# A change to a kernel

A Trainium2 kernel in raw Bass. Each change is traced through the code before it is run; then its result is given, and at the end why.

## The inputs

The reference program's inputs, by name, type and shape:

~~~text
L0_attn_x: float32 [8, 256, 128]
L0_attn_Wqkv: float32 [128, 384]
L0_attn_bqkv: float32 [384]
L0_attn_Wout: float32 [128, 128]
L0_attn_bout: float32 [128]
L0_ffn_gate_w: float32 [128, 16]
L0_ffn_gate_b: float32 [16]
L0_ffn_shared_wg: float32 [128, 64]
L0_ffn_shared_wu: float32 [128, 64]
L0_ffn_shared_wd: float32 [64, 128]
L0_ffn_experts_wg: float32 [16, 128, 64]
L0_ffn_experts_wu: float32 [16, 128, 64]
L0_ffn_experts_wd: float32 [16, 64, 128]
~~~

## The kernel

This version passes the check below. Parts that the changes do not touch are left out, as marked.

~~~python
import numpy as np
import concourse.bass as bass
from concourse import mybir
from contextlib import ExitStack
B, T, C, H, D = 8, 256, 128, 16, 8
E, I, TOPK = 16, 64, 2
P = 128
GB = 2
G = B // GB
GT = GB * T
NTB = GT // P
NT = G * NTB
SB = T // P
NQ = 4
QB = H // NQ
NBLK = B * QB
LEAD = 4
NX = E + 1
PRODUCTS = ((0, 0), (1, 0), (2, 0), (0, 1), (1, 1), (0, 2))
RUNS = (((0, 3, 0), (3, 2, 0), (5, 1, 0)), ((0, 3, 0), (3, 2, 1), (5, 1, 2)))
WRITES = sum(len(runs) for runs in RUNS)
TERMS = len(PRODUCTS)
PARTS = 3
KROWS = TERMS * D
MROW = 2 * KROWS
MROWS = 2 * PARTS
KALL = MROW + MROWS
SCALE = float(D) ** -0.5
EPS = 1e-5
QT = 4
QUADS = 12
TILES = QT * QUADS
SLOTS = TILES * P
RING = 3
ZERO = 387
OUTS = 3
FIRST, LAST = -LEAD, NBLK + 1
FIRST_SHARED, FIRST_SPARSE = 0, 46
XRING = 7
XW = C + 1
PICKED = 8
SCRATCH_ORDER = ((0, 2), (1, 0), (0, 1), (1, 1), (0, 0), (1, 2))
SPLIT_STAGES = 5
PART_STAGES = (1, 3, 4)
SPLIT_BLOCK = {
    (1, 0, 0): -3, (1, 1, 0): -2, (1, 0, 1): 2, (1, 1, 1): 2,
    (2, 0, 0): 5, (2, 1, 0): 5, (2, 0, 1): 10, (2, 1, 1): 10,
    (3, 0, 0): 14, (3, 1, 0): 15, (3, 0, 1): 17, (3, 1, 1): 18,
}
RESIDUAL_BLOCK = {11: 0, 12: 1, 13: 2, 16: 3}
SCRATCH_BLOCK = {2: -1, 3: 4, 4: 7, 5: 12, 6: 16, 7: 19}
ROUTE_STAGES = 12
PLACE_STAGES = 7
ROUTE_STEP = -14
PLACE_STEP = -5
SORTED_LEAD, STORED_LAG = 5, 12
SCATTER_BLOCK = -1
SCATTERS = 4
GATHER_BLOCK = 20
GATHERS = 4
BETWEEN = 4
GATHER_TILES = tuple(range(NT - NTB, NT)) + tuple(range(NT - NTB))
def gather_order():
    order = []
    for n in range(NT + BETWEEN):
        if n < NT:
            order.append((n, 0))
        if n >= BETWEEN:
            order.append((n - BETWEEN, 1))
    return order
def sparse_step(j):
    return FIRST_SPARSE + (5 * j) // 2
def plan():
    at = {}
    def put(kind, n, blk, i):
        at.setdefault((blk, i), []).append((kind, n))
    put("RANK", 0, (PLACE_STEP - 2) // 4, (PLACE_STEP - 2) % 4)
    for g in range(G):
        step = 4 * FIRST_SHARED + 4 * g
        put("U", g, step // 4, step % 4)
        put("H", g, (step + 3) // 4, (step + 3) % 4)
    for h in range(2 * B):
        put("M", h, (8 * h - 6) // 4, (8 * h - 6) % 4)
    for g, blk in ((1, 0), (2, 8), (3, 16)):
        put("V", g, blk, 3)
    for g, blk in ((1, -4), (2, 2), (3, 12)):
        put("Q0", g, blk, 0)
        put("Q1", g, blk, 2)
        put("K0", g, blk + 1, 0)
        put("K1", g, blk + 1, 2)
    for j in range(QUADS):
        step = sparse_step(j)
        for kind, late in (("T", 0), ("U", 2), ("H", 7), ("D", 10)):
            put(kind, G + j, (step + late) // 4, (step + late) % 4)
    for b in range(B):
        blk = QB * (b + 1)
        put("T1", b, blk + 1, 0)
        if b < B - 1:
            put("T2", b, blk + 1, 2)
        if (b < B - 2 and b % GB == 1) or b == B - 2:
            put("O1", b, blk + 2, 1)
    return at
PROLOGUE = (("X", 0), ("Q0", 0), ("Q1", 0), ("K0", 0), ("K1", 0), ("X", 1), ("X", 2), ("X", 3), ("GATE", 0),
            ("V", 0))
EPILOGUE = (("T2", B - 1), ("O1", B - 1))
PLAN = plan()
def items(blk, i):
    return PLAN.get((blk, i), [])
def items_before(blk, i):
    return PLAN.get((blk - 1, NQ - 1) if i == 0 else (blk, i - 1), [])
def steps():
    return [(blk, i) for blk in range(FIRST, LAST + 1) for i in range(NQ)]
def ring_uses():
    listed = list(PROLOGUE) + [what for at in steps() for what in items(*at)] + list(EPILOGUE)
    return {what: k for k, what in enumerate(listed)}
def last_projection(b):
    return b - 1 if b % GB == 0 else b - 2
def projected_tiles(b):
    first = 0 if b < B - 2 else SB * (b % GB)
    return first, SB * (b % GB + 1)
def layer_kernel(nc, x, wqk, wv, bias, wout, bout, gate_w, gate_b, wgu, wd,
                 cos, sin, ident, identb, iota, steps128, earlier, before, tileno, kones, out):
    f32, bf16, u32, i32 = mybir.dt.float32, mybir.dt.bfloat16, mybir.dt.uint32, mybir.dt.int32
    ALU = mybir.AluOpType
    ACT = mybir.ActivationFunctionType
    AX = mybir.AxisListType
    F_USE = ring_uses()
    q_dram = nc.dram_tensor("q_parts", [B, 4, NQ, KROWS, T], bf16).ap()
    k_dram = nc.dram_tensor("k_parts", [B, 4, NQ, KROWS, T], bf16).ap()
    xs_dram = nc.dram_tensor("x_sorted", [SLOTS, XW], f32).ap()
    ys_dram = nc.dram_tensor("y_sorted", [SLOTS, C], f32).ap()
    ctx = ExitStack()
    with ctx:
        def sb(name, shape, dt=f32):
            return ctx.enter_context(nc.sbuf_tensor(name, shape, dt))
        def ps(name):
            return ctx.enter_context(nc.psum_tensor(name, [P, 512], f32))
        def sem(name):
            return ctx.enter_context(nc.semaphore(name))
# ... lines 140 to 143 left out
        ones_sb = sb("ones_sb", [P, P], bf16)
# ... lines 145 to 148 left out
        bias_sb = sb("bias_sb", [P, 5])
        bout_sb = sb("bout_sb", [P, C])
        gateb_sb = sb("gateb_sb", [1, NT, E])
        one_row = sb("one_row", [1, P])
# ... lines 153 to 160 left out
        veps, std, rstd = sb("veps", [P, G, NTB]), sb("std", [P, G, NTB]), sb("rstd", [P, G, NTB])
        shift = sb("shift", [P, G, NTB])
        xw = sb("xw", [P, G, NTB, XW])
        resid = sb("resid", [P, G, NTB, C])
        xT = sb("xT", [P, G, GT])
        rope = sb("rope", [P, 2, 2, GT])
        rest = sb("rest", [P, 2, GT])
        parts = sb("parts", [P, 2, PARTS, GT], bf16)
        q_hat = sb("q_hat", [P, 2, H // 2, T], bf16)
# ... lines 170 to 186 left out
        mask = sb("mask", [P, NT + 1, E], bf16)
# ... lines 188 to 195 left out
        slot_of = sb("slot_of", [P, NT, TOPK], u32)
        xs = sb("xs", [P, XRING, QT, XW])
# ... lines 198 to 205 left out
        PV, F = ps("PV"), [ps("Fa"), ps("Fb"), ps("Fc")]
# ... lines 207 to 209 left out
        consts_ready, ys_zeroed, hat_zeroed, vx_const, wd_zeroed = (sem(s) for s in (
            "consts_ready", "ys_zeroed", "hat_zeroed", "vx_const", "wd_zeroed"))
        xs_zeroed = sem("xs_zeroed")
        stats_ready, std_ready, shift_ready, xn_ready = (sem(s) for s in (
            "stats_ready", "std_ready", "shift_ready", "xn_ready"))
        bout_added, shared_halved = sem("bout_added"), sem("shared_halved")
        rope_added, rest_ready = sem("rope_added"), sem("rest_ready")
        parts_done = [sem("parts_done0"), sem("parts_done1")]
        scratch_done = [sem("scratch_done0"), sem("scratch_done1")]
        hat_ld = [sem(f"hat_ld{i}") for i in range(4)]
# ... lines 220 to 226 left out
        xs_ld = [sem(f"xs_ld{j}") for j in range(XRING)]
        th_ready, th_scaled, hid_weighed = sem("th_ready"), sem("th_scaled"), sem("hid_weighed")
        ys_done = [sem(f"ys_done{k}") for k in range(OUTS)]
        first_added = [sem(f"first_added{k}") for k in range(PICKED)]
        both_added = [sem(f"both_added{g}") for g in range(G)]
        out_done = sem("out_done")
        dve_step, pool_step = sem("dve_step"), sem("pool_step")
        block = ctx.enter_context(nc.Block())
        def bank_of(key):
            return F[F_USE[key] % RING]
        def filled(engine, key):
            engine.wait_ge(f_ready[F_USE[key] % RING], F_USE[key] // RING + 1)
        def emptied(engine, key):
            engine.wait_ge(f_read[F_USE[key] % RING], F_USE[key] // RING + 1)
        def scratch_run(b, w, run):
            g, slot = b // GB, b % GB
            cols = slice(slot * T, (slot + 1) * T)
            dram, (first, count, part) = (q_dram, k_dram)[w], RUNS[w][run]
            src = parts[:, w, part:part + count, cols] if w == 0 else \
                parts[:, w, part:part + 1, cols].broadcast_to([P, count, T])
            return dram[b].rearrange("a j k t -> (a j) k t").rearrange(
                "a (d x) t -> (a d) x t", x=TERMS)[:, first:first + count, :], src
        def hat_rows(h, w, r):
            b, half = h // 2, h % 2
            slot = b % 2
            rows, pairs = slice(KROWS * r, KROWS * (r + 1)), slice(NQ * half, NQ * (half + 1))
            hat = q_hat[rows, slot, pairs, :] if w == 0 else k_hat[rows, slot, pairs, r, :]
            return hat, (q_dram, k_dram)[w][b, 2 * half + r].rearrange("j k t -> k j t")
        def split_stage(engine, queue, stage, w, g, slot):
            cols = slice(slot * T, (slot + 1) * T)
            whole, left, part = rope[:, w, 0, cols], rest[:, w, cols], [parts[:, w, k, cols] for k in range(PARTS)]
            if stage == 0:
                return engine.tensor_tensor(whole, whole, rope[:, w, 1, cols], ALU.add)
            if stage == 1:
                if g:
                    queue.wait_ge(scratch_done[slot], 16 * WRITES * g)
                return engine.tensor_scalar(part[0], whole, 1.0, 1.0, ALU.mult, ALU.mult)
            if stage == 2:
                return engine.tensor_tensor(left, whole, part[0], ALU.subtract)
            if stage == 3:
                return engine.tensor_scalar(part[1], left, 1.0, 1.0, ALU.mult, ALU.mult)
            return engine.tensor_tensor(part[2], left, part[1], ALU.subtract)
        @block.sync
        def _(sp):
# ... lines 271 to 286 left out
            def scratch(b):
                g, slot = b // GB, b % GB
                if b:
                    sp.wait_ge(parts_done[slot], 2 * PARTS * (g + 1))
                for at, (w, run) in enumerate(SCRATCH_ORDER):
                    if b or w == 0:
                        if not b:
                            sp.wait_ge(parts_done[0], at + 1)
                        dram, parted = scratch_run(b, w, run)
                        sp.dma_start(dram, parted).then_inc(scratch_done[slot], 16)
            def load_hats(h):
                sp.wait_ge(scratch_done[(h // 2) % 2], 16 * WRITES * (h // 4 + 1))
                if h < 4:
                    sp.wait_ge(hat_zeroed, 2)
                else:
                    sp.wait_ge(s2_ready, 2 * NQ * (h - 3))
                for r in range(2):
                    for w in range(1 if h < 2 else 2):
                        hat, dram = hat_rows(h, w, r)
                        sp.dma_start(hat, dram).then_inc(hat_ld[h % 4], 16)
            def load_max(h):
                emptied(sp, ("M", h))
                if h >= 4:
                    sp.wait_ge(s2_ready, 2 * NQ * (h - 3))
                half = h % 2
                sp.dma_start(q_hat[MROW:KALL, (h // 2) % 2, NQ * half:NQ * (half + 1), :],
                             mT[0:MROWS * NQ, h % 2, :]).then_inc(max_ld[h % 4], 16)
# ... lines 314 to 322 left out
            def store_sorted(j):
                rows = ys_dram.rearrange("(j i p) c -> j p i c", i=QT, p=P)
                emptied(sp, ("D", G + j))
                sp.dma_start(rows[j], ys[:, j % OUTS]).then_inc(ys_done[j % OUTS], 16)
# ... lines 327 to 344 left out
                        store_sorted(j)
                if (4 * blk + i + 5) % 8 == 0 and 0 <= 4 * blk + i + 5 < 16 * B:
                    load_max((4 * blk + i + 5) // 8)
            for g in range(G - 1):
                sp.wait_ge(both_added[g], 16 * NTB)
                sp.dma_start(out[g], resid[:, g]).then_inc(out_done, 16)
            last = resid[:, G - 1]
            for s in range(GB):
                emptied(sp, ("O1", GB * (G - 1) + s))
                sp.dma_start(out[G - 1][:, SB * s:SB * (s + 1), :], last[:, SB * s:SB * (s + 1), :]).then_inc(out_done, 16)
            sp.wait_ge(out_done, 16 * (G + 1))
        @block.tensor
        def _(pe):
            owners = {}
            def take(key):
                if F_USE[key] >= RING:
                    pe.wait_ge(f_read[F_USE[key] % RING], F_USE[key] // RING)
                return bank_of(key)
            def give(key, last):
                last.then_inc(f_ready[F_USE[key] % RING], 1)
# ... lines 365 to 513 left out
                                            start=(r == 0 and s == 0), stop=(r == 1 and s == SB - 1))
                if s == SB - 1:
                    last.then_inc(pv_done, 1)
            for kind, n in PROLOGUE:
                fill(kind, n)
            for blk, i in steps():
                q = blk + LEAD
# ... lines 521 to 531 left out
        def _(act):
# ... lines 533 to 540 left out
            def read(kind, n):
                key = (kind, n)
                bank, done = bank_of(key), f_read[F_USE[key] % RING]
                if kind == "X":
                    filled(act, key)
                    nc.scalar.activation(xT[:, n, :], bank[:], ACT.Copy).then_inc(done, 1)
                elif kind == "V":
                    filled(act, key)
                    if n == 0:
                        act.wait_ge(vx_const, 1)
                    elif n >= 2:
                        act.wait_ge(pv_done, QB * GB * (n - 1))
                    v = bank[:].rearrange("p (t a r d) -> p t a r d", t=NTB, r=2, d=D)
                    nc.scalar.activation(vx[:, n % 2, :, 0, :, 0:D], v[:, :, :, 0, :], ACT.Copy)
                    nc.scalar.activation(vx[:, n % 2, :, 1, :, 2 * D:3 * D], v[:, :, :, 1, :], ACT.Copy).then_inc(done, 1)
                elif kind == "RANK":
                    filled(act, key)
                    nc.scalar.activation(counts[:].rearrange("p t e -> p (t e)"), bank[:, 0:(NT + 1) * E],
                                         ACT.Copy).then_inc(done, 1)
                elif kind == "GATE":
                    filled(act, key)
                    nc.scalar.activation(sig[:].rearrange("p t e -> p (t e)"), bank[:, 0:NT * E], ACT.Exp,
                                         scale=-1.0).then_inc(done, 1)
                elif kind == "T":
                    filled(act, key)
                    if n >= G + 2:
                        filled(act, ("U", n - 2))
                    nc.scalar.activation(xsT[:, n % 2, :], bank[:], ACT.Copy).then_inc(done, 1)
                elif kind == "U":
                    filled(act, key)
                    if n >= 2:
                        emptied(act, ("U", n - 2))
                    gate = bank[:].rearrange("p (t u i) -> p t u i", u=2, i=I)[:, :, 0, :]
                    nc.scalar.activation(th[:, n % 2], gate, ACT.Tanh, scale=0.5).then_inc(th_ready, 1)
                elif kind == "H":
                    filled(act, key)
                    if n >= G + 2:
                        filled(act, ("D", n - 2))
                    into = shidT[:, n, :] if n < G else hidT[:, n % 2, :]
                    nc.scalar.activation(into, bank[:, 0:2 * P], ACT.Copy).then_inc(done, 1)
                elif kind == "D":
                    filled(act, key)
                    j = n - G
                    if j >= OUTS:
                        act.wait_ge(ys_done[j % OUTS], 16 * (j // OUTS))
                    nc.scalar.activation(ys[:, j % OUTS].rearrange("p t c -> p (t c)"), bank[:], ACT.Copy).then_inc(done, 1)
                elif kind == "M":
                    filled(act, key)
                    if n >= 2:
                        act.wait_ge(max_ld[(n - 2) % 4], 16 * ((n - 2) // 4 + 1))
                    nc.scalar.activation(mT[0:MROWS * NQ, n % 2, :], bank.bitcast(bf16)[0:MROWS * NQ, 0:T],
                                         ACT.Copy).then_inc(done, 1)
                elif kind == "T2":
                    filled(act, key)
                    if n >= GB:
                        filled(act, ("O1", last_projection(n)))
                    nc.scalar.activation(attnT[:, (n % GB) * T:(n % GB + 1) * T], bank[:, 0:T], ACT.Identity,
                                         bias=bias_sb[:, 4:5]).then_inc(done, 1)
            def normalise(g):
                act.wait_ge(shift_ready, 1 if g == 0 else 2)
                for t in range(NTB):
                    nc.scalar.activation(xw[:, g, t, 0:C], x_sb[:, g, t, :], ACT.Identity, bias=shift[:, g, t:t + 1],
                                         scale=rstd[:, g, t:t + 1]).then_inc(xn_ready, 1)
            act.wait_ge(stats_ready, 1)
            nc.scalar.activation(std[:, 0], veps[:, 0], ACT.Sqrt).then_inc(std_ready, 1)
            normalise(0)
            read("X", 0)
            for w in range(2):
                act.wait_ge(rope_added, w + 1)
                nc.scalar.activation(parts[:, w, 0, 0:T], rope[:, w, 0, 0:T], ACT.Copy).then_inc(parts_done[0], 1)
            for w in range(2):
                act.wait_ge(rest_ready, w + 1)
                nc.scalar.activation(parts[:, w, 1, 0:T], rest[:, w, 0:T], ACT.Copy).then_inc(parts_done[0], 1)
            for at, (w, run) in enumerate(SCRATCH_ORDER):
                if w == 1:
                    act.wait_ge(parts_done[0], at + 1)
                    dram, parted = scratch_run(0, w, run)
                    act.dma_start(dram, parted).then_inc(scratch_done[0], 16)
            act.wait_ge(stats_ready, 2)
            nc.scalar.activation(std[:, 1:], veps[:, 1:], ACT.Sqrt).then_inc(std_ready, 1)
            for g in range(1, G):
                normalise(g)
            for g in range(1, G):
                read("X", g)
            act.wait_ge(scratch_done[0], 16 * WRITES)
            act.wait_ge(hat_zeroed, 2)
            for h in range(2):
                for r in range(2):
                    hat, dram = hat_rows(h, 1, r)
                    act.dma_start(hat, dram).then_inc(hat_ld[h], 16)
            read("GATE", 0)
            read("V", 0)
            act.dma_start(wgu_sb[:], wgu).then_inc(ld_up, 16)
            act.wait_ge(wd_zeroed, 1)
            for z in range(2):
# ... lines 636 to 638 left out
            def halve_shared():
                act.wait_ge(ld_down, 32)
                for z in range(2):
                    half = wd_sb[z][I * z:I * (z + 1), E * C:(E + 1) * C]
                    nc.scalar.activation(half, half, ACT.Copy, scale=0.5).then_inc(shared_halved, 1)
            def exponentials(head):
                act.wait_ge(s2_ready, head + 1)
                if head >= 2 * NQ and head % NQ == 0:
                    act.wait_ge(pv_done, head // NQ - 1)
                nc.scalar.activation(probs[:, head % (2 * NQ), :], S2[head % 2][:], ACT.Exp,
                                     scale=SCALE).then_inc(exp_done, 1)
            for blk, i in steps():
                if blk == 1 and i == 0:
                    halve_shared()
                if i == 2 and blk >= 1 and blk % QB == 0:
                    b = blk // QB - 1
                    act.wait_ge(pv_done, QB * (b + 1))
                    if b:
                        filled(act, ("T1", b - 1))
                    nc.scalar.activation(pv_sb[:].rearrange("p a t -> p (a t)"), PV[:], ACT.Copy).then_inc(pv_copied, 1)
                for kind, n in items_before(blk, i):
                    read(kind, n)
                if 0 <= blk < NBLK:
                    exponentials(blk * NQ + i)
            for kind, n in EPILOGUE:
                read(kind, n)
        @block.vector
        def _(dve):
            counted = [0]
            def step(instruction):
                counted[0] += 1
                instruction.then_inc(dve_step, 1)
            def settled():
                dve.wait_ge(dve_step, counted[0])
            def after(instruction):
                step(instruction)
                settled()
            def moments(gs):
                for g in gs:
                    dve.wait_ge(ld_x[g], 16)
                    for t in range(NTB):
                        last = nc.vector.bn_stats(stats[:, g, t, :], x_sb[:, g, t, :])
                step(last)
            def variances(gs):
                settled()
                for g in gs:
                    for t in range(NTB):
                        last = nc.vector.bn_aggr(mv[:, g, t, :], stats[:, g, t, :])
                after(last)
                nc.vector.tensor_scalar(veps[:, gs[0]:gs[-1] + 1], mv[:, gs[0]:gs[-1] + 1, :, 1], EPS, None,
                                        ALU.add).then_inc(stats_ready, 1)
            def inverse_std(gs, count):
                dve.wait_ge(std_ready, count)
                after(nc.vector.reciprocal(rstd[:, gs[0]:gs[-1] + 1], std[:, gs[0]:gs[-1] + 1]))
# ... lines 693 to 724 left out
            def place_rows(stage):
                key = ("RANK", 0)
                if stage == 0:
                    emptied(dve, key)
                    step(nc.vector.tensor_tensor(
                        over[:], steps_sb[:].unsqueeze(1).broadcast_to([P, E, E]),
                        counts[:, NT, :].unsqueeze(2).broadcast_to([P, E, E]), ALU.is_lt))
                elif stage == 1:
                    settled()
                    step(nc.vector.tensor_reduce(ntile[:], over[:], axis=AX.X, op=ALU.add))
                elif stage == 2:
                    settled()
                    step(nc.vector.tensor_tensor(over[:], before_sb[:], ntile[:].unsqueeze(1).broadcast_to([P, E, E]),
                                                 ALU.mult))
                elif stage == 3:
                    settled()
                    step(nc.vector.tensor_reduce(base[:], over[:], axis=AX.X, op=ALU.add))
                elif stage == 4:
                    settled()
                    nc.vector.tensor_tensor(place[:], counts[:, 0:NT, :], base[:].unsqueeze(1).broadcast_to([P, NT, E]),
                                            ALU.add)
                    step(nc.vector.scalar_tensor_tensor(ends[:], ntile[:], float(P), base[:], ALU.mult, ALU.add))
                elif stage == 5:
                    settled()
                    after(nc.vector.tensor_tensor(
                        placed[:], hot[:], place[:].unsqueeze(2).broadcast_to([P, NT, TOPK, E]), ALU.mult))
                    after(nc.vector.tensor_reduce(topf[:], placed[:], axis=AX.X, op=ALU.add))
                    nc.vector.tensor_copy(slot_of[:], topf[:]).then_inc(slot_ready, 1)
                elif stage == 6:
                    settled()
                    after(nc.vector.tensor_tensor(
                        passed[:], ends[0:1].unsqueeze(1).broadcast_to([1, TILES, E]),
                        tileno_sb[:].unsqueeze(2).broadcast_to([1, TILES, E]), ALU.is_le))
                    after(nc.vector.tensor_reduce(owner[:], passed[:], axis=AX.X, op=ALU.add))
                    nc.vector.tensor_scalar(owner_at[:], owner[:], float(E - 1), float(P), ALU.min,
                                            ALU.mult).then_inc(owner_ready, 1)
            def split_maxima(h, stage):
                slot, half = (h // 2) % 2, h % 2
                m = mx[:, slot, half].rearrange("p t r j -> p (t r) j")
                part = [md[:, :, :, k, :].rearrange("p t r j -> p (t r) j") for k in range(PARTS)]
                left = mrest[:].rearrange("p (a j) -> p a j", j=NQ)
                if stage == 0:
                    dve.wait_ge(s1_read, 2 * NQ * (h + 1))
                    if h:
                        filled(dve, ("M", h - 1))
                    step(nc.vector.tensor_copy(part[0], m))
                elif stage == 1:
                    settled()
                    step(nc.vector.tensor_tensor(left, m, part[0], ALU.subtract))
                elif stage == 2:
                    settled()
                    step(nc.vector.tensor_copy(part[1], left))
                else:
                    settled()
                    nc.vector.tensor_tensor(part[2], left, part[1], ALU.subtract).then_inc(md_ready, 1)
            def read(kind, n):
                key = (kind, n)
                bank, done = bank_of(key), f_read[F_USE[key] % RING]
                if kind in ("Q0", "Q1", "K0", "K1"):
                    w, half = "QK".index(kind[0]), int(kind[1])
                    if n == 0:
                        dve.wait_ge(ld_rope, 32)
                        dve.wait_ge(ld_bias, 16)
                    else:
                        dve.wait_ge(parts_done[1], PARTS * (2 * n - 1 + w))
                    filled(dve, key)
                    nc.vector.scalar_tensor_tensor(rope[:, w, half, :], bank[:], bias_sb[:, 2 * w + half:2 * w + half + 1],
                                                   (cos_sb, sin_sb)[half][:], ALU.add, ALU.mult).then_inc(done, 1)
                elif kind == "U":
                    both = bank[:].rearrange("p (t u i) -> p t u i", u=2, i=I)
                    dve.wait_ge(th_ready, n + 1)
                    nc.vector.scalar_tensor_tensor(th[:, n % 2], th[:, n % 2], 1.0, both[:, :, 0, :],
                                                   ALU.add, ALU.mult).then_inc(th_scaled, 1)
                    if n >= 2:
                        filled(dve, ("H", n - 2))
                    dve.wait_ge(th_scaled, n + 1)
                    nc.vector.tensor_tensor(hid[:, n % 2].rearrange("p (t i) -> p t i", i=I), th[:, n % 2],
                                            both[:, :, 1, :], ALU.mult).then_inc(done, 1)
                elif kind == "T1":
                    filled(dve, key)
                    both = bank[:].rearrange("p (u a k) -> p u a k", u=2 * SB, k=2 * D)
                    after(nc.vector.reciprocal(rden[:], both[:, :, :, D]))
                    if n:
                        filled(dve, ("T2", n - 1))
                    nc.vector.tensor_tensor(attn[:].rearrange("p t (u a d) -> p (t u) a d", u=2, d=D),
                                            both[:, :, :, 0:D],
                                            rden[:].unsqueeze(3).broadcast_to([P, 2 * SB, 2 * NQ, D]),
                                            ALU.mult).then_inc(done, 1)
                elif kind == "O1":
                    first, end = projected_tiles(n)
                    g = n // GB
                    into = resid[:, g, first:end, :].rearrange("p t c -> p (t c)")
                    dve.wait_ge(bout_added, g + 1)
                    if g == G - 1:
                        dve.wait_ge(both_added[g], 16 * NTB)
                    filled(dve, key)
                    nc.vector.tensor_tensor(into, into, bank[:, first * P:end * P], ALU.add).then_inc(done, 1)
            nc.vector.memset(k_hat[0:MROW, 0].rearrange("p a r t -> p (a r t)").bitcast(u32), 0).then_inc(hat_zeroed, 1)
            moments([0])
            variances([0])
            moments([1])
            def shifts(gs, count):
                inverse_std(gs, count)
                g = slice(gs[0], gs[-1] + 1)
                nc.vector.scalar_tensor_tensor(shift[:, g], mv[:, g, :, 0], -1.0, rstd[:, g], ALU.mult,
                                               ALU.mult).then_inc(shift_ready, 1)
            shifts([0], 1)
            for w, kind in enumerate("QK"):
                read(kind + "0", 0)
                read(kind + "1", 0)
                emptied(dve, (kind + "0", 0))
                emptied(dve, (kind + "1", 0))
                split_stage(nc.vector, dve, 0, w, 0, 0).then_inc(rope_added, 1)
                if w == 0:
                    moments([2])
            for w in range(2):
                dve.wait_ge(parts_done[0], w + 1)
                split_stage(nc.vector, dve, 2, w, 0, 0).then_inc(rest_ready, 1)
            moments([3])
            for w in range(2):
                dve.wait_ge(parts_done[0], 4)
                split_stage(nc.vector, dve, 4, w, 0, 0).then_inc(parts_done[0], 1)
            variances([1, 2, 3])
            shifts([1, 2, 3], 2)
            for blk, i in steps():
                q, at = blk + LEAD, 4 * blk + i
                h, stage = (at + 8) // 8, 2 * ((at + 8) % 8)
                splitting = 0 <= h < 2 * B and stage < 4
                if splitting:
                    split_maxima(h, stage)
                for kind, n in items_before(blk, i):
                    read(kind, n)
                if 0 <= q < NBLK:
                    if i == 0 and q % 2 == 0 and q >= 8:
                        dve.wait_ge(md_ready, q // 2 - 3)
                    dve.wait_ge(s1_ready, q * NQ + i + 1)
                    nc.vector.tensor_reduce(mx[:, (q // QB) % 2, (q // 2) % 2, :, q % 2, i],
                                            S1[i % 2][:].rearrange("p (t s) -> p t s", t=SB),
                                            axis=AX.X, op=ALU.max, negate=True).then_inc(s1_read, 1)
                if splitting:
                    split_maxima(h, stage + 1)
# ... lines 866 to 870 left out
                        place_rows(stage)
            for kind, n in EPILOGUE:
                read(kind, n)
        @block.gpsimd
        def _(pool):
            counted = [0]
            def after(instruction):
                counted[0] += 1
                instruction.then_inc(pool_step, 1)
                pool.wait_ge(pool_step, counted[0])
            nc.gpsimd.memset(ys[:, 0].rearrange("p t c -> p (t c)"), 0.0).then_inc(ys_zeroed, 1)
            nc.gpsimd.memset(k_hat[0:MROW, 1].rearrange("p a r t -> p (a r t)").bitcast(u32), 0).then_inc(hat_zeroed, 1)
            nc.gpsimd.memset(one_row[:], 1.0)
            nc.gpsimd.memset(ones_sb[:], 1.0)
            nc.gpsimd.memset(mask[:, NT, :], 0.0).then_inc(consts_ready, 1)
            after(nc.gpsimd.memset(vx[:].rearrange("p g t r a k -> p (g t r a k)"), 0.0))
            for r in range(2):
                last = nc.gpsimd.memset(vx[:, :, :, r, :, 2 * D * r + D:2 * D * r + 2 * D].rearrange(
                    "p g t a k -> p (g t) a k"), 1.0)
            last.then_inc(vx_const, 1)
            pool.wait_ge(vx_const, 1)
            after(nc.gpsimd.memset(wd_sb[0][I:P, :], 0.0))
            nc.gpsimd.memset(wd_sb[1][0:I, :], 0.0).then_inc(wd_zeroed, 1)
            pool.wait_ge(wd_zeroed, 1)
            def split_batch(w, g, slot):
                for kind in ("Q0", "Q1") if w == 0 else ("K0", "K1"):
                    emptied(pool, (kind, g))
                for stage in range(SPLIT_STAGES):
                    instruction = split_stage(nc.gpsimd, pool, stage, w, g, slot)
                    if stage not in PART_STAGES:
                        after(instruction)
                        continue
                    instruction.then_inc(parts_done[slot], 1)
                    if stage < SPLIT_STAGES - 1:
                        pool.wait_ge(parts_done[slot], PARTS * (2 * g + w) + PART_STAGES.index(stage) + 1)
            def residual(g):
                pool.wait_ge(xn_ready, NTB * (g + 1))
                after(nc.gpsimd.tensor_tensor(resid[:, g], x_sb[:, g], xw[:, g, :, 0:C], ALU.add))
                if g == 0:
                    pool.wait_ge(ld_wout, 32)
                nc.gpsimd.tensor_tensor(resid[:, g], resid[:, g], bout_sb[:].unsqueeze(1).broadcast_to([P, NTB, C]),
                                        ALU.add).then_inc(bout_added, 1)
            def weights_beside(k, part):
                rows = slice(part * NT // 2, (part + 1) * NT // 2)
                if k:
                    pool.wait_ge(scattered[part], 16 * NT // 2)
                else:
                    pool.wait_ge(wk_ready, 1)
                nc.gpsimd.tensor_scalar(xw[:].rearrange("p g t c -> p (g t) c")[:, rows, C], wk[:, rows, k], 1.0, 1.0,
                                        ALU.mult, ALU.mult).then_inc(weights_set, 1)
            def scatter(n):
                k, t = n // NT, n % NT
                part = 2 * t // NT
                if n == 0:
                    pool.wait_ge(xs_zeroed, 16)
                    pool.wait_ge(slot_ready, 1)
                if t % (NT // 2) == 0:
                    weights_beside(k, part)
                    pool.wait_ge(weights_set, 2 * k + part + 1)
                nc.gpsimd.indirect_dma_start(
                    xs_dram, bass.IndirectOffsetOnAxis(ap=slot_of[:, t, k:k + 1], axis=0),
                    xw[:, t // NTB, t % NTB, :], None).then_inc(scattered[part], 16)
            def weigh(j):
                emptied(pool, ("U", G + j))
                rows = hid[:, (G + j) % 2].rearrange("p (t i) -> p t i", i=I)
                nc.gpsimd.tensor_tensor(rows, rows, xs[:, j % XRING, :, C:XW].broadcast_to([P, QT, I]),
                                        ALU.mult).then_inc(hid_weighed, 1)
            def gather(p, k):
                t = GATHER_TILES[p]
                g, at = t // NTB, t % NTB
                if p == 0 and k == 0:
                    for j in range(OUTS):
                        pool.wait_ge(ys_done[j], 16 * (QUADS // OUTS))
                if k == 0:
                    if g < G - 1:
                        emptied(pool, ("O1", GB * g + 1))
                    pool.wait_ge(bout_added, g + 1)
                else:
                    pool.wait_ge(first_added[p % PICKED], 16 * (p // PICKED + 1))
                nc.gpsimd.indirect_dma_start(
                    resid[:, g, at, :], None, ys_dram, bass.IndirectOffsetOnAxis(ap=slot_of[:, t, k:k + 1], axis=0),
                    compute_op=ALU.add).then_inc(both_added[g] if k else first_added[p % PICKED], 16)
            for w in range(2):
                split_batch(w, 0, 1)
            for blk, i in steps():
                if i == 0:
# ... lines 957 to 961 left out
                    first = SCATTERS * (blk - SCATTER_BLOCK)
                    for n in range(max(first, 0), min(first + SCATTERS, TOPK * NT)):
                        scatter(n)
                    first = GATHERS * (blk - GATHER_BLOCK)
                    for p, k in gather_order()[max(first, 0):max(first + GATHERS, 0)]:
                        gather(p, k)
                for j in range(QUADS):
                    if sparse_step(j) + 3 == 4 * blk + i:
                        weigh(j)
    return nc
def score_order():
    half, parity, j, d = np.unravel_index(np.arange(C), (2, 2, NQ, D))
    return (8 * half + 2 * j + parity) * D + d
def rope_tables():
    d = score_order() % D
    freq = (np.float32(1.0) / np.float32(10000.0) ** (np.arange(0, D, 2, dtype=np.float32) / np.float32(D))).astype(np.float32)
    angle = (np.arange(T, dtype=np.float32)[None, :] * freq[d % (D // 2)][:, None]).astype(np.float32)
    sign = np.where(d < D // 2, -1.0, 1.0).astype(np.float32)[:, None]
    return (np.tile(np.cos(angle).astype(np.float32), (1, GB)),
            np.tile((np.sin(angle) * sign).astype(np.float32), (1, GB)))
def kernel(**inputs):
# ... lines 983 to 998 left out
    order = np.arange(P)
    arrays = {
# ... lines 1001 to 1010 left out
        "iota": np.tile(np.arange(E, dtype=np.float32), (P, 1)),
        "steps128": np.tile(P * np.arange(E, dtype=np.float32), (P, 1)),
        "earlier": (order[:, None] < order[None, :]).astype(np.float32).astype(bf),
        "before": np.tile(P * (np.arange(E)[None, :] < np.arange(E)[:, None]).astype(np.float32), (P, 1, 1)),
# ... lines 1015 to 1019 left out
    for name, array in arrays.items():
        array = np.ascontiguousarray(array)
        feeds[f"in_{name}"] = array
        args.append(nc.dram_tensor(f"in_{name}", array.shape, mybir.dt.from_np(array.dtype), kind="ExternalInput").ap())
    args.append(nc.dram_tensor("out", [G, P, NTB, C], mybir.dt.float32, kind="ExternalOutput").ap())
# ... lines 1025 to 1028 left out
~~~

## The check

Each version is built for the chip and then run in the instruction-level simulator with its race detector on. The run must end, and the outputs must be finite and agree with the reference within bounds. A version can fail by a data race, a semaphore race, a deadlock, NaN or inf, wrong values, a read of memory that it has not written, or a refusal by the build. The simulator fills memory that was never written with NaN and refuses most reads of bytes that still belong to an earlier tile.

## Change 1, to the kernel above

~~~diff
--- before.py
+++ after.py
@@ -35,39 +35,31 @@
 ZERO = 387
 OUTS = 3
 FIRST, LAST = -LEAD, NBLK + 1
-FIRST_SHARED, FIRST_SPARSE = 0, 46
+FIRST_SHARED, FIRST_SPARSE = 0, 48
+WARM = 40
 XRING = 7
 XW = C + 1
-PICKED = 8
+PICKED = 3
 SCRATCH_ORDER = ((0, 2), (1, 0), (0, 1), (1, 1), (0, 0), (1, 2))
 SPLIT_STAGES = 5
 PART_STAGES = (1, 3, 4)
 SPLIT_BLOCK = {
-    (1, 0, 0): -3, (1, 1, 0): -2, (1, 0, 1): 2, (1, 1, 1): 2,
-    (2, 0, 0): 5, (2, 1, 0): 5, (2, 0, 1): 10, (2, 1, 1): 10,
-    (3, 0, 0): 14, (3, 1, 0): 15, (3, 0, 1): 17, (3, 1, 1): 18,
+    (1, 0, 0): -4, (1, 1, 0): -4, (1, 0, 1): -3, (1, 1, 1): -3,
+    (2, 0, 0): 6, (2, 1, 0): 6, (2, 0, 1): 10, (2, 1, 1): 10,
+    (3, 0, 0): 13, (3, 1, 0): 14, (3, 0, 1): 16, (3, 1, 1): 17,
 }
-RESIDUAL_BLOCK = {11: 0, 12: 1, 13: 2, 16: 3}
-SCRATCH_BLOCK = {2: -1, 3: 4, 4: 7, 5: 12, 6: 16, 7: 19}
+RESIDUAL_BLOCK = {11: 0, 12: 1, 13: 2, 15: 3}
+SCRATCH_BLOCK = {2: -1, 3: 1, 4: 8, 5: 12, 6: 16, 7: 19}
 ROUTE_STAGES = 12
 PLACE_STAGES = 7
-ROUTE_STEP = -14
-PLACE_STEP = -5
-SORTED_LEAD, STORED_LAG = 5, 12
-SCATTER_BLOCK = -1
+ROUTE_STEP = -16
+PLACE_STEP = -8
+SORTED_LEAD, STORED_LAG = 4, 12
+SCATTER_BLOCK = -2
 SCATTERS = 4
-GATHER_BLOCK = 20
-GATHERS = 4
-BETWEEN = 4
-GATHER_TILES = tuple(range(NT - NTB, NT)) + tuple(range(NT - NTB))
-def gather_order():
-    order = []
-    for n in range(NT + BETWEEN):
-        if n < NT:
-            order.append((n, 0))
-        if n >= BETWEEN:
-            order.append((n - BETWEEN, 1))
-    return order
+GATHER_BLOCK = 21
+ADD_STEPS = (113, 117, 125)
+GATHER_GROUPS = (G - 1,) + tuple(range(G - 1))
 def sparse_step(j):
     return FIRST_SPARSE + (5 * j) // 2
 def plan():
@@ -81,9 +73,9 @@
         put("H", g, (step + 3) // 4, (step + 3) % 4)
     for h in range(2 * B):
         put("M", h, (8 * h - 6) // 4, (8 * h - 6) % 4)
-    for g, blk in ((1, 0), (2, 8), (3, 16)):
+    for g, blk in ((0, -3), (1, 0), (2, 8), (3, 16)):
         put("V", g, blk, 3)
-    for g, blk in ((1, -4), (2, 2), (3, 12)):
+    for g, blk in ((2, 2), (3, 12)):
         put("Q0", g, blk, 0)
         put("Q1", g, blk, 2)
         put("K0", g, blk + 1, 0)
@@ -101,7 +93,7 @@
             put("O1", b, blk + 2, 1)
     return at
 PROLOGUE = (("X", 0), ("Q0", 0), ("Q1", 0), ("K0", 0), ("K1", 0), ("X", 1), ("X", 2), ("X", 3), ("GATE", 0),
-            ("V", 0))
+            ("Q0", 1), ("Q1", 1), ("K0", 1), ("K1", 1))
 EPILOGUE = (("T2", B - 1), ("O1", B - 1))
 PLAN = plan()
 def items(blk, i):
@@ -163,7 +155,7 @@
         xw = sb("xw", [P, G, NTB, XW])
         resid = sb("resid", [P, G, NTB, C])
         xT = sb("xT", [P, G, GT])
-        rope = sb("rope", [P, 2, 2, GT])
+        rope = sb("rope", [P, 2, 2, 2, GT])
         rest = sb("rest", [P, 2, GT])
         parts = sb("parts", [P, 2, PARTS, GT], bf16)
         q_hat = sb("q_hat", [P, 2, H // 2, T], bf16)
@@ -227,8 +219,7 @@
         xs_ld = [sem(f"xs_ld{j}") for j in range(XRING)]
         th_ready, th_scaled, hid_weighed = sem("th_ready"), sem("th_scaled"), sem("hid_weighed")
         ys_done = [sem(f"ys_done{k}") for k in range(OUTS)]
-        first_added = [sem(f"first_added{k}") for k in range(PICKED)]
-        both_added = [sem(f"both_added{g}") for g in range(G)]
+        gathered, picked_added = [sem(f"gathered{k}") for k in range(PICKED)], sem("picked_added")
         out_done = sem("out_done")
         dve_step, pool_step = sem("dve_step"), sem("pool_step")
         block = ctx.enter_context(nc.Block())
@@ -254,9 +245,9 @@
             return hat, (q_dram, k_dram)[w][b, 2 * half + r].rearrange("j k t -> k j t")
         def split_stage(engine, queue, stage, w, g, slot):
             cols = slice(slot * T, (slot + 1) * T)
-            whole, left, part = rope[:, w, 0, cols], rest[:, w, cols], [parts[:, w, k, cols] for k in range(PARTS)]
+            whole, left, part = rope[:, g % 2, w, 0, cols], rest[:, w, cols], [parts[:, w, k, cols] for k in range(PARTS)]
             if stage == 0:
-                return engine.tensor_tensor(whole, whole, rope[:, w, 1, cols], ALU.add)
+                return engine.tensor_tensor(whole, whole, rope[:, g % 2, w, 1, cols], ALU.add)
             if stage == 1:
                 if g:
                     queue.wait_ge(scratch_done[slot], 16 * WRITES * g)
@@ -289,11 +280,10 @@
                 if b:
                     sp.wait_ge(parts_done[slot], 2 * PARTS * (g + 1))
                 for at, (w, run) in enumerate(SCRATCH_ORDER):
-                    if b or w == 0:
-                        if not b:
-                            sp.wait_ge(parts_done[0], at + 1)
-                        dram, parted = scratch_run(b, w, run)
-                        sp.dma_start(dram, parted).then_inc(scratch_done[slot], 16)
+                    if not b:
+                        sp.wait_ge(parts_done[0], at + 1)
+                    dram, parted = scratch_run(b, w, run)
+                    sp.dma_start(dram, parted).then_inc(scratch_done[slot], 16)
             def load_hats(h):
                 sp.wait_ge(scratch_done[(h // 2) % 2], 16 * WRITES * (h // 4 + 1))
                 if h < 4:
@@ -301,7 +291,7 @@
                 else:
                     sp.wait_ge(s2_ready, 2 * NQ * (h - 3))
                 for r in range(2):
-                    for w in range(1 if h < 2 else 2):
+                    for w in range(2):
                         hat, dram = hat_rows(h, w, r)
                         sp.dma_start(hat, dram).then_inc(hat_ld[h % 4], 16)
             def load_max(h):
@@ -345,9 +335,10 @@
                         store_sorted(j)
                 if (4 * blk + i + 5) % 8 == 0 and 0 <= 4 * blk + i + 5 < 16 * B:
                     load_max((4 * blk + i + 5) // 8)
-            for g in range(G - 1):
-                sp.wait_ge(both_added[g], 16 * NTB)
-                sp.dma_start(out[g], resid[:, g]).then_inc(out_done, 16)
+            for at, g in enumerate(GATHER_GROUPS):
+                if g < G - 1:
+                    sp.wait_ge(picked_added, TOPK * (at + 1))
+                    sp.dma_start(out[g], resid[:, g]).then_inc(out_done, 16)
             last = resid[:, G - 1]
             for s in range(GB):
                 emptied(sp, ("O1", GB * (G - 1) + s))
@@ -514,6 +505,9 @@
                                             start=(r == 0 and s == 0), stop=(r == 1 and s == SB - 1))
                 if s == SB - 1:
                     last.then_inc(pv_done, 1)
+            pe.wait_ge(consts_ready, 1)
+            for n in range(WARM):
+                nc.tensor.matmul(PV[:, 0:P], ones_sb[:], ones_sb[:], start=True, stop=True)
             for kind, n in PROLOGUE:
                 fill(kind, n)
             for blk, i in steps():
@@ -605,31 +599,19 @@
             nc.scalar.activation(std[:, 0], veps[:, 0], ACT.Sqrt).then_inc(std_ready, 1)
             normalise(0)
             read("X", 0)
+            act.wait_ge(stats_ready, 2)
+            nc.scalar.activation(std[:, 1:], veps[:, 1:], ACT.Sqrt).then_inc(std_ready, 1)
             for w in range(2):
+                normalise(w + 1)
                 act.wait_ge(rope_added, w + 1)
-                nc.scalar.activation(parts[:, w, 0, 0:T], rope[:, w, 0, 0:T], ACT.Copy).then_inc(parts_done[0], 1)
+                nc.scalar.activation(parts[:, w, 0, 0:T], rope[:, 0, w, 0, 0:T], ACT.Copy).then_inc(parts_done[0], 1)
             for w in range(2):
                 act.wait_ge(rest_ready, w + 1)
                 nc.scalar.activation(parts[:, w, 1, 0:T], rest[:, w, 0:T], ACT.Copy).then_inc(parts_done[0], 1)
-            for at, (w, run) in enumerate(SCRATCH_ORDER):
-                if w == 1:
-                    act.wait_ge(parts_done[0], at + 1)
-                    dram, parted = scratch_run(0, w, run)
-                    act.dma_start(dram, parted).then_inc(scratch_done[0], 16)
-            act.wait_ge(stats_ready, 2)
-            nc.scalar.activation(std[:, 1:], veps[:, 1:], ACT.Sqrt).then_inc(std_ready, 1)
-            for g in range(1, G):
-                normalise(g)
+            normalise(3)
             for g in range(1, G):
                 read("X", g)
-            act.wait_ge(scratch_done[0], 16 * WRITES)
-            act.wait_ge(hat_zeroed, 2)
-            for h in range(2):
-                for r in range(2):
-                    hat, dram = hat_rows(h, 1, r)
-                    act.dma_start(hat, dram).then_inc(hat_ld[h], 16)
             read("GATE", 0)
-            read("V", 0)
             act.dma_start(wgu_sb[:], wgu).then_inc(ld_up, 16)
             act.wait_ge(wd_zeroed, 1)
             for z in range(2):
@@ -650,14 +632,14 @@
             for blk, i in steps():
                 if blk == 1 and i == 0:
                     halve_shared()
+                for kind, n in items_before(blk, i):
+                    read(kind, n)
                 if i == 2 and blk >= 1 and blk % QB == 0:
                     b = blk // QB - 1
                     act.wait_ge(pv_done, QB * (b + 1))
                     if b:
                         filled(act, ("T1", b - 1))
                     nc.scalar.activation(pv_sb[:].rearrange("p a t -> p (a t)"), PV[:], ACT.Copy).then_inc(pv_copied, 1)
-                for kind, n in items_before(blk, i):
-                    read(kind, n)
                 if 0 <= blk < NBLK:
                     exponentials(blk * NQ + i)
             for kind, n in EPILOGUE:
@@ -785,10 +767,11 @@
                     if n == 0:
                         dve.wait_ge(ld_rope, 32)
                         dve.wait_ge(ld_bias, 16)
-                    else:
-                        dve.wait_ge(parts_done[1], PARTS * (2 * n - 1 + w))
+                    elif n >= 2:
+                        for slot in range(GB):
+                            dve.wait_ge(parts_done[slot], 2 * PARTS * (n - 1))
                     filled(dve, key)
-                    nc.vector.scalar_tensor_tensor(rope[:, w, half, :], bank[:], bias_sb[:, 2 * w + half:2 * w + half + 1],
+                    nc.vector.scalar_tensor_tensor(rope[:, n % 2, w, half, :], bank[:], bias_sb[:, 2 * w + half:2 * w + half + 1],
                                                    (cos_sb, sin_sb)[half][:], ALU.add, ALU.mult).then_inc(done, 1)
                 elif kind == "U":
                     both = bank[:].rearrange("p (t u i) -> p t u i", u=2, i=I)
@@ -816,7 +799,7 @@
                     into = resid[:, g, first:end, :].rearrange("p t c -> p (t c)")
                     dve.wait_ge(bout_added, g + 1)
                     if g == G - 1:
-                        dve.wait_ge(both_added[g], 16 * NTB)
+                        dve.wait_ge(picked_added, TOPK)
                     filled(dve, key)
                     nc.vector.tensor_tensor(into, into, bank[:, first * P:end * P], ALU.add).then_inc(done, 1)
             nc.vector.memset(k_hat[0:MROW, 0].rearrange("p a r t -> p (a r t)").bitcast(u32), 0).then_inc(hat_zeroed, 1)
@@ -829,23 +812,34 @@
                 nc.vector.scalar_tensor_tensor(shift[:, g], mv[:, g, :, 0], -1.0, rstd[:, g], ALU.mult,
                                                ALU.mult).then_inc(shift_ready, 1)
             shifts([0], 1)
+            moments([2])
+            moments([3])
+            variances([1, 2, 3])
+            shifts([1, 2, 3], 2)
             for w, kind in enumerate("QK"):
                 read(kind + "0", 0)
                 read(kind + "1", 0)
                 emptied(dve, (kind + "0", 0))
                 emptied(dve, (kind + "1", 0))
                 split_stage(nc.vector, dve, 0, w, 0, 0).then_inc(rope_added, 1)
-                if w == 0:
-                    moments([2])
             for w in range(2):
                 dve.wait_ge(parts_done[0], w + 1)
                 split_stage(nc.vector, dve, 2, w, 0, 0).then_inc(rest_ready, 1)
-            moments([3])
             for w in range(2):
                 dve.wait_ge(parts_done[0], 4)
                 split_stage(nc.vector, dve, 4, w, 0, 0).then_inc(parts_done[0], 1)
-            variances([1, 2, 3])
-            shifts([1, 2, 3], 2)
+            for kind in ("Q0", "Q1", "K0", "K1"):
+                read(kind, 1)
+            def add_picked(at):
+                g, slot = GATHER_GROUPS[at], at % PICKED
+                dve.wait_ge(bout_added, G)
+                dve.wait_ge(gathered[slot], 16 * TOPK * NTB * (at // PICKED + 1))
+                if g < G - 1:
+                    emptied(dve, ("O1", GB * g + 1))
+                for k in range(TOPK):
+                    if k:
+                        dve.wait_ge(picked_added, TOPK * at + k)
+                    nc.vector.tensor_tensor(resid[:, g], resid[:, g], xs[:, TOPK * slot + k, :, 0:C], ALU.add).then_inc(picked_added, 1)
             for blk, i in steps():
                 q, at = blk + LEAD, 4 * blk + i
                 h, stage = (at + 8) // 8, 2 * ((at + 8) % 8)
@@ -854,6 +848,8 @@
                     split_maxima(h, stage)
                 for kind, n in items_before(blk, i):
                     read(kind, n)
+                if at in ADD_STEPS:
+                    add_picked(ADD_STEPS.index(at))
                 if 0 <= q < NBLK:
                     if i == 0 and q % 2 == 0 and q >= 8:
                         dve.wait_ge(md_ready, q // 2 - 3)
@@ -871,6 +867,7 @@
                         place_rows(stage)
             for kind, n in EPILOGUE:
                 read(kind, n)
+            add_picked(G - 1)
         @block.gpsimd
         def _(pool):
             counted = [0]
@@ -878,11 +875,11 @@
                 counted[0] += 1
                 instruction.then_inc(pool_step, 1)
                 pool.wait_ge(pool_step, counted[0])
+            nc.gpsimd.memset(one_row[:], 1.0)
+            nc.gpsimd.memset(mask[:, NT, :], 0.0)
+            nc.gpsimd.memset(ones_sb[:], 1.0).then_inc(consts_ready, 1)
             nc.gpsimd.memset(ys[:, 0].rearrange("p t c -> p (t c)"), 0.0).then_inc(ys_zeroed, 1)
             nc.gpsimd.memset(k_hat[0:MROW, 1].rearrange("p a r t -> p (a r t)").bitcast(u32), 0).then_inc(hat_zeroed, 1)
-            nc.gpsimd.memset(one_row[:], 1.0)
-            nc.gpsimd.memset(ones_sb[:], 1.0)
-            nc.gpsimd.memset(mask[:, NT, :], 0.0).then_inc(consts_ready, 1)
             after(nc.gpsimd.memset(vx[:].rearrange("p g t r a k -> p (g t r a k)"), 0.0))
             for r in range(2):
                 last = nc.gpsimd.memset(vx[:, :, :, r, :, 2 * D * r + D:2 * D * r + 2 * D].rearrange(
@@ -935,21 +932,17 @@
                 rows = hid[:, (G + j) % 2].rearrange("p (t i) -> p t i", i=I)
                 nc.gpsimd.tensor_tensor(rows, rows, xs[:, j % XRING, :, C:XW].broadcast_to([P, QT, I]),
                                         ALU.mult).then_inc(hid_weighed, 1)
-            def gather(p, k):
-                t = GATHER_TILES[p]
-                g, at = t // NTB, t % NTB
-                if p == 0 and k == 0:
+            def gather(at):
+                g, slot = GATHER_GROUPS[at], at % PICKED
+                if at == 0:
                     for j in range(OUTS):
                         pool.wait_ge(ys_done[j], 16 * (QUADS // OUTS))
-                if k == 0:
-                    if g < G - 1:
-                        emptied(pool, ("O1", GB * g + 1))
-                    pool.wait_ge(bout_added, g + 1)
-                else:
-                    pool.wait_ge(first_added[p % PICKED], 16 * (p // PICKED + 1))
-                nc.gpsimd.indirect_dma_start(
-                    resid[:, g, at, :], None, ys_dram, bass.IndirectOffsetOnAxis(ap=slot_of[:, t, k:k + 1], axis=0),
-                    compute_op=ALU.add).then_inc(both_added[g] if k else first_added[p % PICKED], 16)
+                elif at >= PICKED:
+                    pool.wait_ge(picked_added, TOPK * (at - PICKED + 1))
+                for t in range(NTB):
+                    for k in range(TOPK):
+                        nc.gpsimd.indirect_dma_start(xs[:, TOPK * slot + k, t, 0:C], None, ys_dram, bass.IndirectOffsetOnAxis(
+                            ap=slot_of[:, NTB * g + t, k:k + 1], axis=0)).then_inc(gathered[slot], 16)
             for w in range(2):
                 split_batch(w, 0, 1)
             for blk, i in steps():
@@ -962,9 +955,8 @@
                     first = SCATTERS * (blk - SCATTER_BLOCK)
                     for n in range(max(first, 0), min(first + SCATTERS, TOPK * NT)):
                         scatter(n)
-                    first = GATHERS * (blk - GATHER_BLOCK)
-                    for p, k in gather_order()[max(first, 0):max(first + GATHERS, 0)]:
-                        gather(p, k)
+                    if 0 <= blk - GATHER_BLOCK < G:
+                        gather(blk - GATHER_BLOCK)
                 for j in range(QUADS):
                     if sparse_step(j) + 3 == 4 * blk + i:
                         weigh(j)
~~~

### Trace

1. Hunks, in order.
   - Constants: `FIRST_SPARSE` 48, `WARM` 40, `PICKED` 3, new block tables, `ROUTE_STEP` -16, `PLACE_STEP` -8, `SORTED_LEAD` 4, `SCATTER_BLOCK` -2, `GATHER_BLOCK` 21, `ADD_STEPS`, `GATHER_GROUPS` = (3, 0, 1, 2).
   - Plan: V 0 moves to block -3, and Q/K of group 1 move into the prologue, which alters `F_USE`.
   - `rope` gains a dimension indexed by `g % 2`.
   - Semaphores: `gathered[3]` and `picked_added` replace `first_added` and `both_added`.
   - SP: takes all of scratch 0 and hats 0 and 1. The output loop waits on `picked_added`.
   - PE: 40 warm matmuls into PV.
   - ACT: earlier `std`, normalise spread out, DMAs removed, item reads ahead of the PV copy.
   - DVE: statistics before Q/K, Q/K 1 read in the prologue, `add_picked`.
   - Pool: memset order, gathers into `xs`.

2. Prologue ring. Uses and banks: X0 0/0, Q0 1/1, Q1 2/2, K0 3/0, K1 4/1, X1 5/2, X2 6/0, X3 7/1, GATE 8/2, then group 1: Q0 9/0, Q1 10/1, K0 11/2, K1 12/0. After them come RANK 13 (step -10), V0 14 (step -9) and M0 15 (step -6).
   - Can PE and the readers block each other? K0 needs X0 read; X1 needs Q1 read by DVE. DVE reads all of group 0 without X1. ACT reads X1 to X3 and GATE after the split of group 0.
   - Use 11 needs GATE read, and use 12 needs use 9 read; DVE reads those in order. No cycle in this order.

3. Does the statistics order close on itself? DVE: `shifts([0], 1)`, moments 2 and 3, `variances([1, 2, 3])`, then `inverse_std` waits `std_ready` 2.
   - ACT supplies that after `read("X", 0)` and `stats_ready` 2. X0 needs only normalise(0), released by `shift_ready` 1.
   - ACT `normalise(1)` then waits `shift_ready` 2, which DVE gives before any Q/K read. `xn_ready` still rises in order 0, 1, 2, 3.
   - DVE now needs x loads 2 and 3 before any `rope_added`. Their issue is in left-out lines. In the old code `moments([2])` preceded the second `rope_added` and `moments([3])` the fifth `parts_done`, both needed by scratch 0, so those loads could not sit behind scratch 0 on SP. That rules out the suspected deadlock.

4. Scratch 0 on SP. `parts_done[0]` goes 1, 2 (ACT part 0 of w 0, 1), 3, 4 (part 1), 5, 6 (DVE part 2). The six entries of `SCRATCH_ORDER` read w0 part 0; w1 part 0; w0 parts from 0, count 2; w1 part 1; w0 all three; w1 part 2. Waits `at + 1` match each one. Six DMAs give 96 = 16 * WRITES. Hats 0 and 1 now get four DMAs on SP, so `hat_ld` still reaches 64, behind `hat_zeroed` 2 and `scratch_done[0]` 96. The removed ACT waits guarded only ACT's removed DMAs.

5. `rope` by parity. Group 1 writes rope[1] while Pool still splits group 0 slot 1 in rope[0], so no wait is required. For n = 2 DVE waits both `parts_done[slot]` >= 6, all of group 0; for n = 3 both >= 12, all of group 1. ACT reads `rope[:, 0, w, 0, 0:T]`, the same bytes stage 0 writes.
   - `rest` and `parts` are not doubled. Pool's (1, w, 0) at block -4: stage 1 waits `scratch_done[0]` >= 96, which follows all six group-0 parts, so `rest` slot 0 and `parts` are free. Slot 1 at block -3 needs scratch 1, which is absent from `SCRATCH_BLOCK`; its issue is in left-out SP lines.
   - Middle: group 2 slot 0 at block 6 needs batch 2 stored (SP -1); slot 1 at 10 needs batch 3 (1). Last: group 3 at 13/14 needs batch 4 (8), at 16/17 needs batch 5 (12). Scratches 4 to 7 at 8, 12, 16, 19 follow splits 6, 10, 14, 17. No circular wait.

6. Routing. RANK is filled at -10, read by ACT in step -9, and `place_rows(0)` starts at -8: the same gaps as the constant gives by construction. `slot_ready` comes at stage 5, step -6. Pool stalls at block -2 on it. Would DVE need later Pool work to reach -6? DVE needs scores of q 0 to 2, batch 0 only, and no Pool split. It does not. The stage rate of route is in left-out lines; two stages per step would end at -11, ahead of RANK. That count is not printed, and stays a small risk.

7. Sparse steps at 48 + (5j)//2: the last j = 11 has T 75, U 77, weigh 78, H 82, D 85, store 87. H(n-2) and U(n) share a step, with H put first since j grows; D(n-2) at s+5 precedes H(n) at s+7. Pool splits at block 13 and 14 need Q/K 3 read by steps 51 and 55; weigh 0 (step 51) is issued before block 13 and H of j=0 is at 55, so nothing inverts.

8. Gathers into `xs`. Indices 2*slot + k are 0 to 5, under XRING 7; the slice `[P, C]` fits beside column C. Who still uses `xs`? `gather(0)` waits each `ys_done[j]` >= 64, four stores per semaphore. A store follows D, D follows H, and H follows the weighed hidden rows and T, so PE and Pool reads and all loads are finished. Pool has issued weigh 11 at step 78, before block 21 (step 84).
   - Each gather makes 8 DMAs, 128. `add_picked(0)` waits 128; at = 3 waits 256 on slot 0. Gather 3 is held by `picked_added` >= 2, so slot 0's bytes were already read and 128 cannot be met by the wrong DMAs.
   - The transfer is a plain gather, no accumulation; repeated source rows are harmless.

9. `add_picked`. at 0 (step 113) g 3; at 1 (117) g 0 after O1 1; at 2 (125) g 1 after O1 3; at 3 after the epilogue, g 2 after O1 5. `bout_added` >= 4 orders Pool's residual writes. Second add waits 2*at + 1, which covers the same-engine read after write the Trainium skill warns of in its DVE page on DRAIN. O1 6 is read at step 122 behind `picked_added` >= 2, O1 7 too. SP waits 4, 6, 8 for g 0, 1, 2; `out_done` gets 3 + 2 = 5 DMAs, matching `G + 1`. Operands are all `[P, 4, 128]` f32 in SBUF, legal on DVE.

10. Warm matmuls. `consts_ready` now rides on the `ones_sb` memset itself, so the bf16 operand is written. Output `PV[:, 0:P]` is one bank; no other engine touches PV until ACT's copy, after `pv_done`. The later attention group starts with `start=(r == 0 and s == 0)`, which clears the bank's bits, so stale sums are dropped. `one_row` and the mask column precede on Pool under one increment, and the later scores and RANK readers come long after.

11. ACT order at i == 2. The items read first are those of (4(b+1), 1); T1 b sits at (4(b+1)+1, 0), so none depends on `pv_copied`. A D read may wait `ys_done`, served by SP without PV. V0 on ACT is in step -8, before any attention at block 0, and waits `vx_const`.

12. Space: `rope` grows by 8 KiB per partition; the full total cannot be formed from the printed lines.

13. Weighing. No printed counter or buffer fails. The riskiest new access is the gather into `xs`, closed by `pool.wait_ge(ys_done[j], 16 * (QUADS // OUTS))` and, on reuse, by `picked_added`. Residual risks are the unseen route rate and the SP prologue order, where a fault would be a deadlock. The forecast is a pass.

Verdict before the run: it passes the check (chance of passing: 82 in 100).

### Result

The version passed the check. It also gave the right result on a Trainium2 chip.

## Why change 1 passed

A near version deadlocked:

~~~text
DeadlockException: Deadlock detected!
simulate(): machine quiescent with 7 timeline(s) still parked — deadlock:
  Core 0: PE waits for ACT, ACT waits for PE.
  Core 0: PE is stuck at I-1588 (TensorLoad, kernel.py:402): f_read0 (Sem152) is 23 and must be >= 24. ACT I-2854 (Activation, kernel.py:580) would add 1, but comes 3 instructions after I-2850, where ACT is stuck; 16 more instructions would add to it.
  Core 0: ACT is stuck at I-2850 (EventSemaphore, just before kernel.py:640): pv_done (Sem147) is 15 and must be >= 16. PE I-1601 (Matmult, kernel.py:502) would add 1, but comes 8 instructions after I-1588, where PE is stuck; 16 more instructions would add to it.
[cut]
~~~

From that version to this one:

~~~diff
--- before.py
+++ after.py
@@ -633,4 +633,6 @@
                 if blk == 1 and i == 0:
                     halve_shared()
+                for kind, n in items_before(blk, i):
+                    read(kind, n)
                 if i == 2 and blk >= 1 and blk % QB == 0:
                     b = blk // QB - 1
@@ -639,6 +641,4 @@
                         filled(act, ("T1", b - 1))
                     nc.scalar.activation(pv_sb[:].rearrange("p a t -> p (a t)"), PV[:], ACT.Copy).then_inc(pv_copied, 1)
-                for kind, n in items_before(blk, i):
-                    read(kind, n)
                 if 0 <= blk < NBLK:
                     exponentials(blk * NQ + i)
~~~

The place most easily broken is ACT at `i == 2` of a block divisible by `QB`. With `FIRST_SPARSE` at 48, step 65 holds four ring items in this order: D of j=3, H of j=4, U of j=6, T of j=7. Counting `ring_uses()` puts 69 items before them, so D is use 69 and T use 72, both in bank 0 of `RING = 3`. `take` for T therefore waits for `f_read[0]` >= 24, which needs D to have been read.

In the near version ACT first ran `act.wait_ge(pv_done, QB * (b + 1))`, 16 for b=3, and only then read step 65's items. The message shows this: PE stuck on `f_read0`, 23 of 24, ACT on `pv_done`, 15 of 16, and PE's matmul that would add to `pv_done` standing behind PE's own stuck instruction. The ACT activation three instructions later is likely D's read.

The passing version puts `for kind, n in items_before(blk, i): read(kind, n)` ahead of the copy, so D's bank is freed first. The old kernel had the unsafe order too, but with `FIRST_SPARSE` 46 step 65 held only an H and a U, and two items cannot wrap a ring of three. The rule comes from the code and the message: a step with more items than `RING` needs its first item read before PE can go on.

The trace in hindsight. The forecast was right. Step 11 came nearest: it saw the items read first and checked that none of them depends on `pv_copied`, which is why the new order is safe. It never asked what the old order would do, never counted step 65's four items against `RING = 3`, and step 7 checked pairs of items without totals per step. Step 13 named the `xs` gather as the riskiest access instead. Steps 3, 5 and 6 rested partly on left-out lines (x loads, the issue of scratch 1, the route rate), and step 12 formed no space total. The pass settles those doubts for the build and the simulator, and the result on the chip was also right.

To carry over. When a change shifts items in a shared bank ring, count the items in each step; where a step holds more than the ring has banks, check that no reader waits, before its first read, for work the filling engine does after the fills.
